# Conditioning-weight staging for the second token tile moved into the idle x buffers, with the first gate/up loads and dequantisation brought forward

A Trainium2 kernel in raw Bass, reviewed for correctness before it was run.

## The reference

~~~python
import numpy as np
import jax
import jax.numpy as jnp
def _softmax(x, axis=-1):
    return jax.nn.softmax(x, axis=axis)
def _gelu(x):
    return jax.nn.gelu(x, approximate=True)
def _silu(x):
    return jax.nn.silu(x)
def _sigmoid(x):
    return jax.nn.sigmoid(x)
def _layernorm(x, axis=-1, eps=1e-05):
    m = jnp.mean(x, axis=axis, keepdims=True)
    v = jnp.var(x, axis=axis, keepdims=True)
    return (x - m) / jnp.sqrt(v + eps)
def _scatter_add(tgt, idx, src, axis=0):
    return tgt.at[idx].add(src)
def _segment_sum(src, seg, n):
    return jax.ops.segment_sum(src, seg, n)
kernel_name = 'mk_adaln_ffn_d1_seqx_r4_b45fbd'
def setup_inputs(seed: int=0):
    np.random.seed(seed)
    _w = jnp.asarray
    def _rec_inputs():
        import jax
        import jax.numpy as jnp
        _rk = jax.random.key(seed)
        x = -0.000125 + 0.9999 * jax.random.normal(jax.random.fold_in(_rk, 1), (8, 256, 1024), jnp.float32)
        _lenS = 256 - jax.random.randint(jax.random.fold_in(_rk, 7), (8,), 0, max(1, 256 // 4) + 1, jnp.int32)
        _lenS2 = 256 - jax.random.randint(jax.random.fold_in(_rk, 8), (8,), 0, max(1, 256 // 4) + 1, jnp.int32)
        itok_B_0_23 = jax.random.randint(jax.random.fold_in(_rk, 11), (8,), 0, 24, jnp.int32)
        return (x, itok_B_0_23)
    x, itok_B_0_23 = _rec_inputs()
    def _L0_cond_setup():
        import jax, jax.numpy as jnp
        import numpy as np
        R = 16
        ALPHA = 32
        SCALING = ALPHA / R
        SLOTS = 32
        IN_F = 1024
        OUT_F = 1024
        B, T = (8, 256)
        key = jax.random.key(seed)
        k1, k2, k3, k4, k5, k6 = jax.random.split(key, 6)
        x = jax.random.normal(k1, (B, T, IN_F), dtype=jnp.float32)
        adapter_mapping = jax.random.randint(k2, (B,), 0, SLOTS, dtype=jnp.int32)
        W = jax.random.normal(k3, (OUT_F, IN_F), dtype=jnp.float32) * 0.02
        b = jax.random.normal(k4, (OUT_F,), dtype=jnp.float32) * 0.02
        lora_As = jax.random.normal(k5, (SLOTS, IN_F, R), dtype=jnp.float32) * 0.02
        lora_Bs = jax.random.normal(k6, (SLOTS, R, OUT_F), dtype=jnp.float32) * 0.02
        return {'x': x, 'adapter_mapping': adapter_mapping, 'W': W, 'b': b, 'lora_As': lora_As, 'lora_Bs': lora_Bs}
    _L0_cond_all = _L0_cond_setup()
    _L0_cond_in = {k: v for k, v in _L0_cond_all.items() if k in ('W', 'b', 'lora_As', 'lora_Bs')}
    del _L0_cond_all
    def _L0_ffn_setup():
        import jax, jax.numpy as jnp
        import numpy as np
        GROUP = 64
        def dequantize(W_q, scale, zero):
            out, half = W_q.shape
            hi = W_q >> 4 & 15
            lo = W_q & 15
            w = jnp.stack([hi, lo], axis=-1).reshape(out, half * 2).astype(scale.dtype)
            w = w.reshape(out, -1, GROUP)
            w = (w - zero[:, :, None]) * scale[:, :, None]
            return w.reshape(out, half * 2)
        key = jax.random.key(seed)
        ks = jax.random.split(key, 10)
        hidden, inter = (1024, 2752)
        B, S = (4, 256)
        x = jax.random.normal(ks[0], (B, S, hidden), dtype=jnp.float32)
        gate_Wq = jax.random.randint(ks[1], (inter, hidden // 2), 0, 64, dtype=jnp.int32)
        up_Wq = jax.random.randint(ks[2], (inter, hidden // 2), 0, 64, dtype=jnp.int32)
        down_Wq = jax.random.randint(ks[3], (hidden, inter // 2), 0, 64, dtype=jnp.int32)
        gate_scale = jax.random.uniform(ks[4], (inter, hidden // GROUP)) * 0.01 + 0.0001
        gate_zero = jax.random.uniform(ks[5], (inter, hidden // GROUP)) * 15.0
        up_scale = jax.random.uniform(ks[6], (inter, hidden // GROUP)) * 0.01 + 0.0001
        up_zero = jax.random.uniform(ks[7], (inter, hidden // GROUP)) * 15.0
        down_scale = jax.random.uniform(ks[8], (hidden, inter // GROUP)) * 0.01 + 0.0001
        down_zero = jax.random.uniform(ks[9], (hidden, inter // GROUP)) * 15.0
        return {'x': x, 'gate_Wq': gate_Wq, 'up_Wq': up_Wq, 'down_Wq': down_Wq, 'gate_scale': gate_scale, 'gate_zero': gate_zero, 'up_scale': up_scale, 'up_zero': up_zero, 'down_scale': down_scale, 'down_zero': down_zero}
    _L0_ffn_all = _L0_ffn_setup()
    _L0_ffn_in = {k: v for k, v in _L0_ffn_all.items() if k in ('gate_Wq', 'up_Wq', 'down_Wq', 'gate_scale', 'gate_zero', 'up_scale', 'up_zero', 'down_scale', 'down_zero')}
    del _L0_ffn_all
    return {'x': x, 'itok_B_0_23': itok_B_0_23, 'L0_cond_W': _L0_cond_in['W'], 'L0_cond_b': _L0_cond_in['b'], 'L0_cond_lora_As': _L0_cond_in['lora_As'], 'L0_cond_lora_Bs': _L0_cond_in['lora_Bs'], 'L0_ffn_gate_Wq': _L0_ffn_in['gate_Wq'], 'L0_ffn_up_Wq': _L0_ffn_in['up_Wq'], 'L0_ffn_down_Wq': _L0_ffn_in['down_Wq'], 'L0_ffn_gate_scale': _L0_ffn_in['gate_scale'], 'L0_ffn_gate_zero': _L0_ffn_in['gate_zero'], 'L0_ffn_up_scale': _L0_ffn_in['up_scale'], 'L0_ffn_up_zero': _L0_ffn_in['up_zero'], 'L0_ffn_down_scale': _L0_ffn_in['down_scale'], 'L0_ffn_down_zero': _L0_ffn_in['down_zero']}
def reference(x, itok_B_0_23, L0_cond_W, L0_cond_b, L0_cond_lora_As, L0_cond_lora_Bs, L0_ffn_gate_Wq, L0_ffn_up_Wq, L0_ffn_down_Wq, L0_ffn_gate_scale, L0_ffn_gate_zero, L0_ffn_up_scale, L0_ffn_up_zero, L0_ffn_down_scale, L0_ffn_down_zero):
    import jax
    import jax.numpy as jnp
    def _L0_cond_ref(x, adapter_mapping, W, b, lora_As, lora_Bs):
        import jax, jax.numpy as jnp
        import numpy as np
        R = 16
        ALPHA = 32
        SCALING = ALPHA / R
        SLOTS = 32
        IN_F = 1024
        OUT_F = 1024
        B, T = (8, 256)
        base_out = jnp.einsum('bti,oi->bto', x, W) + b
        A = lora_As[adapter_mapping]
        Bm = lora_Bs[adapter_mapping]
        lora_h = jnp.einsum('bti,bir->btr', x, A)
        lora_out = jnp.einsum('btr,bro->bto', lora_h, Bm)
        return base_out + lora_out * SCALING
    def _L0_ffn_ref(x, gate_Wq, up_Wq, down_Wq, gate_scale, gate_zero, up_scale, up_zero, down_scale, down_zero):
        import jax, jax.numpy as jnp
        import numpy as np
        GROUP = 64
        def dequantize(W_q, scale, zero):
            out, half = W_q.shape
            hi = W_q >> 4 & 15
            lo = W_q & 15
            w = jnp.stack([hi, lo], axis=-1).reshape(out, half * 2).astype(scale.dtype)
            w = w.reshape(out, -1, GROUP)
            w = (w - zero[:, :, None]) * scale[:, :, None]
            return w.reshape(out, half * 2)
        Wg = dequantize(gate_Wq, gate_scale, gate_zero)
        Wu = dequantize(up_Wq, up_scale, up_zero)
        Wd = dequantize(down_Wq, down_scale, down_zero)
        g = jnp.einsum('bsh,ih->bsi', x, Wg)
        u = jnp.einsum('bsh,ih->bsi', x, Wu)
        h = jax.nn.silu(g) * u
        return jnp.einsum('bsi,hi->bsh', h, Wd)
    x = x + _L0_ffn_ref(_L0_cond_ref(x, itok_B_0_23, L0_cond_W, L0_cond_b, L0_cond_lora_As, L0_cond_lora_Bs), L0_ffn_gate_Wq, L0_ffn_up_Wq, L0_ffn_down_Wq, L0_ffn_gate_scale, L0_ffn_gate_zero, L0_ffn_up_scale, L0_ffn_up_zero, L0_ffn_down_scale, L0_ffn_down_zero)
    return x
_drawn_inputs = setup_inputs
def setup_inputs(seed=0):
    import zlib
    import numpy as np
    out = dict(_drawn_inputs(seed))
    spreads = {}
    factors = {'L0_cond_b': 8.0}
    for name, (base, spread) in spreads.items():
        noise = np.random.default_rng([zlib.crc32(name.encode()), seed]).standard_normal(out[name].shape)
        drawn = base * np.exp(spread * noise) if base else spread * noise
        out[name] = jnp.asarray(drawn.astype(out[name].dtype))
    for name, factor in factors.items():
        out[name] = (out[name] * factor).astype(out[name].dtype)
    return out
~~~

## The kernel before

This version passed the check below.

~~~python
from contextlib import ExitStack
import concourse.bass as bass
from concourse import mybir
F32 = mybir.dt.float32
F32R = mybir.dt.float32r
I32 = mybir.dt.int32
ALU = mybir.AluOpType
ACT = mybir.ActivationFunctionType
ds = bass.ds
P = 128
D = 1024
KT = D // P
MB = KT // 2
NT = 512
BT = 256
R = 16
HALVES = 2
TN = 2
HT = TN * NT
INTER = 2752
PAIRS = INTER // (2 * P)
NPAIR = PAIRS + 1
TAIL = INTER - PAIRS * 2 * P
LASTM = TAIL - P
TAILJ = TAIL // 2
GROUPS = 16
LORA_SCALE = 2.0
SLOTS = 32
X_CHUNKS = 4
UNITS = TN * KT
GU = NPAIR * 4
UP = GU - TN
DN = TN * KT
DH = NPAIR * DN
SP_PAIR = 6
STEPS = 4 + PAIRS * SP_PAIR + 2
CR = 4
def build(nc, xT, idx, wT, bias, loraA, loraB, guq, gusz, dq, dsz, out):
    ctx = ExitStack()
    with ctx:
        def sb(name, shape, dt):
            return ctx.enter_context(nc.sbuf_tensor(name, shape, dt))
        def pb(name, shape):
            return ctx.enter_context(nc.psum_tensor(name, shape, F32))
        def sem(name):
            return ctx.enter_context(nc.semaphore(name))
        Ch = sb("Ch", [P, KT, HT], F32R)
        Cl = sb("Cl", [P, KT, HT], F32R)
        acc = sb("acc", [P, KT, HT], F32)
        Wh = sb("Wh", [P, 2, 2 * D], F32R)
        Wl = sb("Wl", [P, 2, 2 * D], F32R)
        Hh = sb("Hh", [P, 2 * TN * HT], F32R)
        Hl = sb("Hl", [P, 2 * TN * HT], F32R)
        raw = sb("raw", [P, 2, D], I32)
        sz = sb("sz", [P, 2, 2, 2, P], F32)
        rawd = sb("rawd", [P, D], I32)
        szd = sb("szd", [P, 2, D], F32)
        tmp = sb("tmp", [P, 2, D], F32)
        sg = sb("sg", [P, 2, NT], F32)
        hf = sb("hf", [P, 2, NT], F32)
        lh = sb("lh", [P, NT], F32R)
        araw = sb("araw", [P, 2, KT * R], F32)
        A = sb("A", [P, 2 * KT, 3 * R], F32R)
        unused = sb("unused", [P, 1], F32)
        bcol = sb("bcol", [P, KT], F32)
        pg = pb("pg", [P, 2, 2, NT])
        pd = pb("pd", [P, 4, NT])
        x_in = [sem(f"x_in{c}") for c in range(X_CHUNKS)]
        w_in = [sem(f"w_in{q}") for q in range(2)]
        gu_in = [sem(f"gu_in{q}") for q in range(2)]
        d_in = sem("d_in")
        a_in = sem("a_in")
        b_in = sem("b_in")
        acc_in = [sem(f"acc_in{n}") for n in range(TN)]
        bias_in = sem("bias_in")
        stored = sem("stored")
        acc_free = sem("acc_free")
        szd_zero = sem("szd_zero")
        lora_zero = sem("lora_zero")
        x_high = sem("x_high")
        a_high = sem("a_high")
        b_high = sem("b_high")
        w_high = sem("w_high")
        lh_high = sem("lh_high")
        c_high = sem("c_high")
        q_high = sem("q_high")
        h_high = sem("h_high")
        sig_done = sem("sig_done")
        set_loaded = sem("set_loaded")
        u_copied = sem("u_copied")
        x_split = sem("x_split")
        a_split = sem("a_split")
        b_split = sem("b_split")
        w_split = sem("w_split")
        lh_split = sem("lh_split")
        c_split = sem("c_split")
        gu_split = sem("gu_split")
        wd_split = sem("wd_split")
        h_split = sem("h_split")
        unpacked = sem("unpacked")
        centered = sem("centered")
        scaled = sem("scaled")
        silu_done = sem("silu_done")
        hf_done = sem("hf_done")
        added = sem("added")
        lora_mm = sem("lora_mm")
        c_mm = sem("c_mm")
        g_mm = sem("g_mm")
        u_mm = sem("u_mm")
        d_mm = sem("d_mm")
        block = ctx.enter_context(nc.Block())
        def f(ap):
            return ap.bitcast(F32)
        x_raw = [tmp[:, 0, :], tmp[:, 1, :], sg[:, :, :].rearrange("p s n -> p (s n)"),
                 hf[:, :, :].rearrange("p s n -> p (s n)")]
        def x_part(n, c):
            if n == 0 and c == 0:
                return Wl[:, 0, D:2 * D], Wl[:, 1, D:2 * D]
            return tuple(t[:, c * 2 * NT:(c + 1) * 2 * NT] for t in (Hh, Hl))
        def gu_part(t, slot, v):
            return t[:, slot, :].rearrange("p (g v n) -> p g v n", g=2, v=2)[:, :, v, :]
        def wd_part(t, tile):
            return t[:, TN * HT + tile * D:TN * HT + (tile + 1) * D]
        def h_part(t, tile, n, p0=0, p1=P):
            return t[p0:p1, tile * HT + n * NT:tile * HT + (n + 1) * NT]
        def step(j, i):
            return 4 + j * SP_PAIR + i
        @block.sync
        def _(sp):
            sp.dma_start(bcol[:, :], bias).then_inc(bias_in, 16)
            def load_gate_up(half, T, slot):
                sp.dma_start(raw[:, slot, :], guq[ds(T, 1), :, :].rearrange("t p n -> (t p) n"))\
                    .then_inc(gu_in[slot], 16)
                sp.dma_start(sz[:, slot, :, :, :].rearrange("p z g n -> p (z g n)"),
                             gusz[ds(T, 1), :, :].rearrange("t g n -> (t g) n").unsqueeze(1)
                             .broadcast_to([GROUPS, P // GROUPS, 4 * P])).then_inc(gu_in[slot], 16)
            def load_down(T):
                sp.dma_start(rawd[:, :], dq[ds(T, 1), :, :].rearrange("t p n -> (t p) n")).then_inc(d_in, 16)
                sp.dma_start(szd[:, :, :].rearrange("p z n -> p (z n)"),
                             dsz[ds(T, 1), :, :].rearrange("t g n -> (t g) n").unsqueeze(1)
                             .broadcast_to([4, P // 4, 2 * D])).then_inc(d_in, 16)
            with sp.Fori(0, HALVES) as half:
                def load_x(n, c):
                    if n > 0:
                        sp.wait_ge(x_split, half * 2 * X_CHUNKS + c + 1)
                    elif c < 2:
                        sp.wait_ge(wd_split, half * 2 * NPAIR + CR)
                    else:
                        sp.wait_ge(h_split, half * GU + CR)
                    sp.dma_start(x_raw[c], xT[ds(half * TN + n, 1), :, c * 2 * NT:(c + 1) * 2 * NT]
                                 .rearrange("t p n -> (t p) n")).then_inc(x_in[c], 16)
                def load_w(n, o):
                    i = n * KT + o
                    if i >= 2:
                        sp.wait_ge(w_split, half * UNITS + i - 1)
                    else:
                        sp.wait_ge(scaled, half * STEPS + CR)
                    sp.dma_start(f(raw[:, o % 2, :]), wT[o, :, :]).then_inc(w_in[o % 2], 16)
                def load_a(n):
                    if n > 0:
                        sp.wait_ge(a_split, half * TN + n)
                    for b in range(2):
                        sp.dma_start(araw[:, b, :], loraA[ds(adapters[n * 2 + b], 1), :, :]
                                     .rearrange("s p n -> (s p) n")).then_inc(a_in, 16)
                def load_b(n):
                    if n > 0:
                        sp.wait_ge(b_split, half * TN + n)
                    else:
                        sp.wait_ge(szd_zero, half + 1)
                    for b in range(2):
                        for r in range(0, P, 32):
                            sp.dma_start(szd[r:r + R, b, :], loraB[ds(adapters[n * 2 + b], 1), :, :]
                                         .rearrange("s p n -> (s p) n")).then_inc(b_in, 16)
                load_x(0, 0)
                load_w(0, 0)
                load_x(0, 1)
                adapters = [sp.value_load(idx[0:1, ds(half * TN * 2 + b, 1)], min_val=0, max_val=SLOTS - 1)
                            for b in range(TN * 2)]
                load_a(0)
                load_x(0, 2)
                load_x(0, 3)
                load_w(0, 1)
                load_b(0)
                for o in range(2, 4):
                    load_w(0, o)
                for c in range(X_CHUNKS):
                    load_x(1, c)
                load_a(1)
                load_b(1)
                for o in range(4, KT):
                    load_w(0, o)
                for o in range(KT):
                    load_w(1, o)
                for t in range(2):
                    sp.wait_ge(w_split, half * UNITS + UNITS - 1 + t)
                    load_gate_up(half, t, t)
                sp.wait_ge(b_split, half * TN + TN)
                load_down(0)
                sp.wait_ge(acc_free, half + 1)
                for n in range(TN):
                    sp.dma_start(acc[:, :, n * NT:(n + 1) * NT],
                                 xT[ds(half * TN + n, 1), :, :].rearrange("t p (k c) -> (t p) k c", k=KT))\
                        .then_inc(acc_in[n], 16)
                with sp.Fori(0, PAIRS) as j:
                    for t in range(2):
                        sp.wait_ge(scaled, half * STEPS + j * SP_PAIR + 2 * t + 2 + CR)
                        load_gate_up(half, j * 2 + 2 + t, t)
                    sp.wait_ge(scaled, half * STEPS + step(j, 2) + CR)
                    load_down(j + 1)
                sp.wait_ge(scaled, half * STEPS + step(PAIRS, 1) + CR)
                load_down(NPAIR)
        @block.gpsimd
        def _(pool):
            pool.memset(f(lh[:, :]), 0.0).then_inc(lora_zero, 1)
            pool.memset(f(A[:, :, :]), 0.0).then_inc(lora_zero, 1)
            pool.sem_inc(acc_free, 1)
            with pool.Fori(0, HALVES) as half:
                for n in range(TN):
                    for q in range(2):
                        pool.wait_ge(added, half * DH + PAIRS * DN + n * KT + (q + 1) * 4 + CR)
                        pool.wait_ge(added, CR)
                        pool.dma_start(out[ds(half * TN + n, 1), :, q * 4 * NT:(q + 1) * 4 * NT]
                                       .rearrange("t p (k c) -> (t p) k c", k=4),
                                       acc[:, q * 4:(q + 1) * 4, n * NT:(n + 1) * NT]).then_inc(stored, 16)
                pool.wait_ge(stored, (half + 1) * 64)
                pool.sem_inc(acc_free, 1)
            pool.wait_ge(stored, HALVES * 64)
        @block.scalar
        def _(act):
            act.wait_ge(lora_zero, 2)
            act.activation(unused[0:1, :], f(lh[0:1, 0:1]), ACT.Sigmoid).then_inc(set_loaded, 1)
            act.wait_ge(set_loaded, 1)
            def round_to(dst, src, done, by=1):
                act.activation(dst, src, ACT.Copy).then_inc(done, by)
            with act.Fori(0, HALVES) as half:
                def round_x(n, c):
                    if n == 0:
                        if c == 0:
                            act.wait_ge(g_mm, half * GU + CR)
                        elif c == 1:
                            act.wait_ge(d_mm, half * DH + CR)
                    elif c == 1:
                        act.wait_ge(c_mm, half * UNITS + KT)
                    act.wait_ge(x_in[c], (half * TN + n + 1) * 16)
                    round_to(x_part(n, c)[0], x_raw[c], x_high)
                def round_w(n, o):
                    i = n * KT + o
                    if i >= 2:
                        act.wait_ge(c_mm, half * UNITS + i - 1)
                    elif i == 0:
                        act.wait_ge(g_mm, half * GU + CR)
                    act.wait_ge(w_in[o % 2], (half * KT + i // 2 + 1) * 16)
                    round_to(Wh[:, o % 2, 0:D], f(raw[:, o % 2, :]), w_high)
                def round_a(n):
                    if n > 0:
                        act.wait_ge(lora_mm, half * TN + n)
                    act.wait_ge(a_in, (half * TN + n + 1) * 32)
                    round_to(A[:, :, 0:R], araw[:, :, :].rearrange("p b (k r) -> p (b k) r", r=R), a_high)
                def round_b(n):
                    act.wait_ge(b_in, (half * TN + n + 1) * 128)
                    for b in range(2):
                        round_to(Wh[:, b, D:2 * D], szd[:, b, :], b_high)
                def evac(n, o):
                    act.wait_ge(c_mm, half * UNITS + n * KT + o + 1)
                    act.activation(Ch[:, o, n * NT:(n + 1) * NT], pd[:, o % 4, :], ACT.Identity,
                                   bias=bcol[:, o:o + 1]).then_inc(c_high, 1)
                def evac_lora(n):
                    act.wait_ge(lora_mm, half * TN + n + 1)
                    for r, of in ((0, 0), (64, 0), (96, 32)):
                        act.activation(lh[r:r + R, :].rearrange("p (b n) -> p b n", b=2), pg[of:of + R, 0, :, 0:BT],
                                       ACT.Copy, scale=LORA_SCALE).then_inc(lh_high, 1)
                round_x(0, 0)
                round_w(0, 0)
                round_x(0, 1)
                round_a(0)
                round_x(0, 2)
                round_x(0, 3)
                round_w(0, 1)
                round_b(0)
                evac_lora(0)
                act.wait_ge(bias_in, 16)
                for o in range(KT - 2):
                    round_w(0, o + 2)
                    evac(0, o)
                    if o == 3:
                        round_x(1, 0)
                        round_a(1)
                evac(0, KT - 2)
                round_w(1, 0)
                for c in range(1, X_CHUNKS):
                    round_x(1, c)
                evac(0, KT - 1)
                round_w(1, 1)
                round_b(1)
                evac_lora(1)
                for o in range(KT - 2):
                    round_w(1, o + 2)
                    evac(1, o)
                evac(1, KT - 2)
                def round_q(v, dst, src):
                    act.wait_ge(scaled, half * STEPS + v + 1 + CR)
                    round_to(dst, src, q_high, 2)
                def round_gate_up(v0, t):
                    for v in range(2):
                        round_q(v0 + v, gu_part(Wh, t, v), tmp[:, v, :].rearrange("p (g n) -> p g n", g=2))
                def sigmoid(j, u):
                    act.wait_ge(g_mm, half * GU + j * 4 + u + 1 + CR)
                    act.activation(sg[:, u % 2, :], pg[:, u % 2, 0, :], ACT.Sigmoid).then_inc(sig_done, 1)
                def round_h(j, u):
                    act.wait_ge(hf_done, half * GU + j * 4 + u + 1)
                    round_to(h_part(Hh, u // 2, u % 2), hf[:, u % 2, :], h_high)
                for g in range(2):
                    act.wait_ge(c_mm, half * UNITS + UNITS - 1 + g)
                    for v in range(2):
                        act.wait_ge(scaled, half * STEPS + v + 1 + CR)
                        round_to(gu_part(Wh, 0, v)[:, g, :], tmp[:, v, g * NT:(g + 1) * NT], q_high)
                evac(1, KT - 1)
                round_gate_up(2, 1)
                with act.Fori(0, PAIRS) as j:
                    act.wait_ge(d_mm, half * DH + j * DN + CR)
                    round_q(step(j, 0), wd_part(Hh, 0), tmp[:, 0, :])
                    sigmoid(j, 0)
                    round_h(j, 0)
                    round_q(step(j, 1), wd_part(Hh, 1), tmp[:, 1, :])
                    sigmoid(j, 1)
                    round_h(j, 1)
                    act.wait_ge(u_mm, half * UP + j * 4 + 2)
                    round_gate_up(step(j, 2), 0)
                    sigmoid(j, 2)
                    round_h(j, 2)
                    sigmoid(j, 3)
                    round_h(j, 3)
                    act.wait_ge(u_mm, half * UP + j * 4 + 4)
                    round_gate_up(step(j, 4), 1)
                j = PAIRS
                act.wait_ge(d_mm, half * DH + j * DN + CR)
                round_q(step(j, 0), wd_part(Hh, 0), tmp[:, 0, :])
                sigmoid(j, 0)
                round_h(j, 0)
                round_q(step(j, 1), wd_part(Hh, 1), tmp[:, 1, :])
                sigmoid(j, 1)
                round_h(j, 1)
                for n in range(TN):
                    act.wait_ge(g_mm, half * GU + j * 4 + 2 + n + 1 + CR)
                    act.activation(sg[0:LASTM, n, :], pg[0:LASTM, n, 0, :], ACT.Sigmoid).then_inc(sig_done, 1)
                    act.activation(hf[0:LASTM, n, :], pg[LASTM:P, n, 0, :], ACT.Copy).then_inc(u_copied, 1)
                    act.wait_ge(hf_done, half * GU + j * 4 + 2 + n + 1)
                    round_to(h_part(Hh, 1, n, 0, LASTM), hf[0:LASTM, n, :], h_high)
        @block.vector
        def _(dve):
            dve.sem_inc(scaled, CR)
            dve.sem_inc(wd_split, CR)
            dve.sem_inc(added, CR)
            dve.sem_inc(h_split, CR)
            dve.memset(szd[:, :, :], 0.0).then_inc(szd_zero, 1)
            def low(dst, src, high, done, by=1):
                dve.tensor_tensor(dst, src, high, ALU.subtract).then_inc(done, by)
            with dve.Fori(0, HALVES) as half:
                def dequantise(v, parts, zeros, scales, shape, q, tmp_read):
                    dve.wait_ge(*tmp_read)
                    for i, (p0, p1, packed, high) in enumerate(parts):
                        dst = tmp[p0:p1, q, :].bitcast(I32)
                        if high:
                            ins = dve.tensor_scalar(dst, packed, 4, 15, ALU.arith_shift_right, ALU.bitwise_and)
                        else:
                            ins = dve.tensor_scalar(dst, packed, 15, None, ALU.bitwise_and)
                        if i == len(parts) - 1:
                            ins.then_inc(unpacked, 1)
                    dve.wait_ge(unpacked, half * STEPS + v + 1)
                    dve.tensor_tensor(shape(tmp[:, q, :]), shape(tmp[:, q, :].bitcast(I32)), zeros, ALU.subtract)\
                       .then_inc(centered, 1)
                    dve.wait_ge(centered, half * STEPS + v + 1)
                    dve.tensor_tensor(shape(tmp[:, q, :]), shape(tmp[:, q, :]), scales, ALU.mult).then_inc(scaled, 1)
                def dequantise_gate_up(v, slot, nib, landed, tmp_read):
                    if nib == 0:
                        dve.wait_ge(gu_in[slot], landed)
                    zs = [sz[:, slot, i, :, :].unsqueeze(2).broadcast_to([P, 2, MB, P]) for i in range(2)]
                    dequantise(v, [(0, P, raw[:, slot, :], nib == 0)], zs[0], zs[1],
                               lambda a: a.rearrange("p (g m c) -> p g m c", g=2, m=MB), nib, tmp_read)
                def low_gate_up(v, t, nib):
                    dve.wait_ge(q_high, half * 2 * STEPS + 2 * v + 2)
                    low(gu_part(Wl, t, nib), tmp[:, nib, :].rearrange("p (g n) -> p g n", g=2),
                        f(gu_part(Wh, t, nib)), gu_split, 2)
                def low_wd(v, tile):
                    dve.wait_ge(q_high, half * 2 * STEPS + 2 * v + 2)
                    low(wd_part(Hl, tile), tmp[:, tile, :], f(wd_part(Hh, tile)), wd_split)
                def flat(a):
                    return a
                def low_x(n, c):
                    dve.wait_ge(x_high, half * 2 * X_CHUNKS + n * X_CHUNKS + c + 1)
                    high, rest = x_part(n, c)
                    low(rest, x_raw[c], f(high), x_split)
                def low_w(n, o):
                    dve.wait_ge(w_high, half * UNITS + n * KT + o + 1)
                    low(Wl[:, o % 2, 0:D], f(raw[:, o % 2, :]), f(Wh[:, o % 2, 0:D]), w_split)
                def low_a(n):
                    dve.wait_ge(a_high, half * TN + n + 1)
                    low(A[:, :, 2 * R:3 * R], araw[:, :, :].rearrange("p b (k r) -> p (b k) r", r=R),
                        f(A[:, :, 0:R]), a_split)
                def low_b(n):
                    dve.wait_ge(b_high, (half * TN + n + 1) * 2)
                    low(Wh[64:64 + R, :, D:2 * D], szd[64:64 + R, :, :], f(Wh[64:64 + R, :, D:2 * D]), b_split)
                def low_lora(n):
                    dve.wait_ge(lh_high, (half * TN + n + 1) * 3)
                    dve.scalar_tensor_tensor(lh[32:32 + R, :].rearrange("p (b n) -> p b n", b=2),
                                             pg[0:R, 0, :, 0:BT], LORA_SCALE,
                                             f(lh[0:R, :]).rearrange("p (b n) -> p b n", b=2),
                                             op0=ALU.mult, op1=ALU.subtract).then_inc(lh_split, 1)
                def low_c(n, o):
                    dve.wait_ge(c_high, half * UNITS + n * KT + o + 1)
                    dve.scalar_tensor_tensor(Cl[:, o, n * NT:(n + 1) * NT], pd[:, o % 4, :],
                                             bcol[:, o:o + 1], f(Ch[:, o, n * NT:(n + 1) * NT]),
                                             op0=ALU.add, op1=ALU.subtract).then_inc(c_split, 1)
                low_x(0, 0)
                low_w(0, 0)
                low_x(0, 1)
                low_a(0)
                low_x(0, 2)
                low_x(0, 3)
                low_w(0, 1)
                low_b(0)
                low_lora(0)
                for o in range(KT - 2):
                    low_w(0, o + 2)
                    low_c(0, o)
                    if o == 3:
                        low_x(1, 0)
                        low_a(1)
                low_c(0, KT - 2)
                low_w(1, 0)
                for c in range(1, X_CHUNKS):
                    low_x(1, c)
                low_c(0, KT - 1)
                low_w(1, 1)
                low_b(1)
                low_lora(1)
                for o in range(KT - 3):
                    low_w(1, o + 2)
                    low_c(1, o)
                low_w(1, KT - 1)
                first = (half * NPAIR + 1) * 32
                dequantise_gate_up(0, 0, 0, first, (x_split, half * 2 * X_CHUNKS + X_CHUNKS + 1))
                dequantise_gate_up(1, 0, 1, first, (x_split, half * 2 * X_CHUNKS + X_CHUNKS + 2))
                low_c(1, KT - 3)
                for g in range(2):
                    for v in range(2):
                        dve.wait_ge(q_high, half * 2 * STEPS + g * 2 + v + 1)
                        low(gu_part(Wl, 0, v)[:, g, :], tmp[:, v, g * NT:(g + 1) * NT],
                            f(gu_part(Wh, 0, v)[:, g, :]), gu_split)
                low_c(1, KT - 2)
                low_c(1, KT - 1)
                dequantise_gate_up(2, 1, 0, first, (gu_split, half * 2 * GU + 3))
                dequantise_gate_up(3, 1, 1, first, (gu_split, half * 2 * GU + 4))
                low_gate_up(2, 1, 0)
                low_gate_up(3, 1, 1)
                def make_h(j, u):
                    s = u % 2
                    dve.wait_ge(sig_done, half * GU + j * 4 + u + 1)
                    dve.tensor_tensor(sg[:, s, :], pg[:, s, 0, :], sg[:, s, :], ALU.mult).then_inc(silu_done, 1)
                    dve.wait_ge(u_mm, half * UP + j * 4 + u + 1)
                    dve.wait_ge(silu_done, half * GU + j * 4 + u + 1)
                    dve.tensor_tensor(hf[:, s, :], pg[:, s, 1, :], sg[:, s, :], ALU.mult).then_inc(hf_done, 1)
                def low_h(j, u):
                    dve.wait_ge(h_high, half * GU + j * 4 + u + 1)
                    low(h_part(Hl, u // 2, u % 2), hf[:, u % 2, :], f(h_part(Hh, u // 2, u % 2)), h_split)
                def add(j, n, m):
                    i = n * KT + m
                    if m == 0:
                        dve.wait_ge(acc_in[n], (half + 1) * 16)
                    dve.wait_ge(d_mm, half * DH + j * DN + i + 1 + CR)
                    a = acc[:, m, n * NT:(n + 1) * NT]
                    dve.tensor_tensor(a, a, pd[:, i % 4, :], ALU.add).then_inc(added, 1)
                with dve.Fori(0, PAIRS) as j:
                    dve.wait_ge(d_in, (half * (NPAIR + 1) + j + 1) * 32)
                    dequantise(step(j, 0), [(0, P, rawd[:, :], True)], szd[:, 0, :], szd[:, 1, :], flat, 0,
                               (gu_split, half * 2 * GU + j * 8 + 6))
                    low_wd(step(j, 0), 0)
                    make_h(j, 0)
                    low_h(j, 0)
                    dequantise(step(j, 1), [(0, P, rawd[:, :], False)], szd[:, 0, :], szd[:, 1, :], flat, 1,
                               (gu_split, half * 2 * GU + j * 8 + 8))
                    low_wd(step(j, 1), 1)
                    make_h(j, 1)
                    low_h(j, 1)
                    landed = (half * NPAIR + j + 2) * 32
                    dequantise_gate_up(step(j, 2), 0, 0, landed, (wd_split, half * 2 * NPAIR + 2 * j + 1 + CR))
                    dequantise_gate_up(step(j, 3), 0, 1, landed, (wd_split, half * 2 * NPAIR + 2 * j + 2 + CR))
                    low_gate_up(step(j, 2), 0, 0)
                    low_gate_up(step(j, 3), 0, 1)
                    dequantise_gate_up(step(j, 4), 1, 0, landed, (gu_split, half * 2 * GU + j * 8 + 10))
                    dequantise_gate_up(step(j, 5), 1, 1, landed, (gu_split, half * 2 * GU + j * 8 + 12))
                    make_h(j, 2)
                    low_h(j, 2)
                    make_h(j, 3)
                    low_h(j, 3)
                    for n in range(TN):
                        for m in range(KT):
                            add(j, n, m)
                            if n == 0 and m < 2:
                                low_gate_up(step(j, 4 + m), 1, m)
                j = PAIRS
                dve.wait_ge(d_in, (half * (NPAIR + 1) + j + 1) * 32)
                dequantise(step(j, 0), [(0, TAILJ, rawd[0:TAILJ, :], True), (TAILJ, P, rawd[TAILJ:P, :], False)],
                           szd[:, 0, :], szd[:, 1, :], flat, 0, (gu_split, half * 2 * GU + 2 * GU - 2))
                low_wd(step(j, 0), 0)
                make_h(j, 0)
                low_h(j, 0)
                dve.wait_ge(d_in, (half * (NPAIR + 1) + j + 2) * 32)
                dequantise(step(j, 1), [(0, P, rawd[:, :], False)], szd[:, 0, :], szd[:, 1, :], flat, 1,
                           (gu_split, half * 2 * GU + 2 * GU))
                low_wd(step(j, 1), 1)
                make_h(j, 1)
                low_h(j, 1)
                dve.wait_ge(scaled, half * STEPS + STEPS + CR)
                dve.memset(szd[:, :, :], 0.0).then_inc(szd_zero, 1)
                for n in range(TN):
                    i = half * GU + j * 4 + 2 + n + 1
                    dve.wait_ge(sig_done, i)
                    dve.tensor_tensor(sg[0:LASTM, n, :], pg[0:LASTM, n, 0, :], sg[0:LASTM, n, :], ALU.mult)\
                       .then_inc(silu_done, 1)
                    dve.wait_ge(silu_done, i)
                    dve.wait_ge(u_copied, half * TN + n + 1)
                    dve.tensor_tensor(hf[0:LASTM, n, :], hf[0:LASTM, n, :], sg[0:LASTM, n, :], ALU.mult)\
                       .then_inc(hf_done, 1)
                    dve.wait_ge(h_high, i)
                    low(h_part(Hh, 1, n, LASTM, P), hf[0:LASTM, n, :], f(h_part(Hh, 1, n, 0, LASTM)), h_split)
                for n in range(TN):
                    for m in range(KT):
                        add(j, n, m)
        @block.tensor
        def _(pe):
            pe.sem_inc(d_mm, CR)
            pe.sem_inc(g_mm, CR)
            with pe.Fori(0, HALVES) as half:
                def lora_in(n, c):
                    for k in (2 * c, 2 * c + 1):
                        for b in range(2):
                            cols = slice((k % 2) * NT + b * BT, (k % 2) * NT + (b + 1) * BT)
                            xh, xl = (t[:, cols] for t in x_part(n, c))
                            pe.matmul(pg[0:3 * R, 0, b, 0:BT], A[:, b * KT + k, :], xh, start=(k == 0), stop=False)
                            last = pe.matmul(pg[0:3 * R, 0, b, 0:BT], A[:, b * KT + k, :], xl, start=False,
                                             stop=(k == KT - 1))
                    return last
                def lora_out(m):
                    for b in range(2):
                        pe.matmul(pd[:, m % 4, b * BT:(b + 1) * BT], Wh[:, b, D + m * P:D + (m + 1) * P],
                                  lh[:, b * BT:(b + 1) * BT], start=False, stop=False)
                def cond_unit(n, m, c):
                    for k in (2 * c, 2 * c + 1):
                        wh, wl = (t[:, m % 2, k * P:(k + 1) * P] for t in (Wh, Wl))
                        xh, xl = (t[:, (k % 2) * NT:(k % 2 + 1) * NT] for t in x_part(n, c))
                        if k == KT - 1:
                            lora_out(m)
                        pe.matmul(pd[:, m % 4, :], wh, xh, start=(k == 0), stop=False)
                        pe.matmul(pd[:, m % 4, :], wh, xl, start=False, stop=False)
                        last = pe.matmul(pd[:, m % 4, :], wl, xh, start=False, stop=(k == KT - 1))
                    return last
                def unit_may_start(n, m):
                    i = n * KT + m
                    if i < 4:
                        pe.wait_ge(added, half * DH + i - 3 + CR)
                    else:
                        pe.wait_ge(c_split, half * UNITS + i - 3)
                    pe.wait_ge(w_split, half * UNITS + i + 1)
                for n in range(TN):
                    def x_ready(c):
                        pe.wait_ge(x_split, half * 2 * X_CHUNKS + n * X_CHUNKS + c + 1)
                    def lora_may_start():
                        pe.wait_ge(h_split, half * GU + CR)
                        pe.wait_ge(a_split, half * TN + n + 1)
                    unit_may_start(n, 0)
                    x_ready(0)
                    cond_unit(n, 0, 0)
                    if n == 0:
                        x_ready(1)
                        cond_unit(n, 0, 1)
                        lora_may_start()
                        lora_in(n, 0)
                        lora_in(n, 1)
                    else:
                        lora_may_start()
                        lora_in(n, 0)
                        x_ready(1)
                        cond_unit(n, 0, 1)
                        lora_in(n, 1)
                    x_ready(2)
                    lora_in(n, 2)
                    x_ready(3)
                    lora_in(n, 3).then_inc(lora_mm, 1)
                    cond_unit(n, 0, 2)
                    unit_may_start(n, 1)
                    for c in range(2):
                        cond_unit(n, 1, c)
                    pe.wait_ge(b_split, half * TN + n + 1)
                    pe.wait_ge(lh_split, half * TN + n + 1)
                    cond_unit(n, 0, 3).then_inc(c_mm, 1)
                    for c in range(2, 4):
                        last = cond_unit(n, 1, c)
                    last.then_inc(c_mm, 1)
                    for m in range(2, KT):
                        unit_may_start(n, m)
                        for c in range(X_CHUNKS):
                            last = cond_unit(n, m, c)
                        last.then_inc(c_mm, 1)
                def project(j, t, n, g):
                    o = pg[:, n, g, :]
                    for k in range(KT):
                        if g == 0 and n == 0 and k % MB == 0:
                            pe.wait_ge(gu_split, half * 2 * GU + j * 8 + t * 4 + (k // MB + 1) * 2)
                        wh, wl = (w[:, t, g * D + k * P:g * D + (k + 1) * P] for w in (Wh, Wl))
                        cs = slice(n * NT, (n + 1) * NT)
                        pe.matmul(o, wh, Ch[:, k, cs], start=(k == 0), stop=False)
                        pe.matmul(o, wh, Cl[:, k, cs], start=False, stop=False)
                        last = pe.matmul(o, wl, Ch[:, k, cs], start=False, stop=(k == KT - 1))
                    return last
                def gate_up_unit(j, t, n):
                    u = t * TN + n
                    pe.wait_ge(h_split, half * GU + j * 4 + u - 1 + CR)
                    if t == 0:
                        pe.wait_ge(c_split, half * UNITS + (n + 1) * KT)
                    project(j, t, n, 0).then_inc(g_mm, 1)
                    project(j, t, n, 1).then_inc(u_mm, 1)
                def down(j, terms):
                    for n in range(TN):
                        pe.wait_ge(h_split, half * GU + j * 4 + 3 + n + CR)
                        if n == 0:
                            pe.wait_ge(wd_split, half * 2 * NPAIR + j * 2 + 2 + CR)
                        for m in range(KT):
                            i = n * KT + m
                            pe.wait_ge(added, half * DH + j * DN + i - 3 + CR)
                            for a, (w, h, tile) in enumerate(terms):
                                lo = TN * HT + tile * D + m * P
                                last = pe.matmul(pd[:, i % 4, :], w[:, lo:lo + P], h_part(h, tile, n),
                                                 start=(a == 0), stop=(a == len(terms) - 1))
                            last.then_inc(d_mm, 1)
                with pe.Fori(0, PAIRS) as j:
                    for t in range(2):
                        for n in range(TN):
                            gate_up_unit(j, t, n)
                    down(j, [(w, h, t) for t in range(2) for w, h in ((Hh, Hh), (Hh, Hl), (Hl, Hh))])
                j = PAIRS
                for n in range(TN):
                    gate_up_unit(j, 0, n)
                for n in range(TN):
                    pe.wait_ge(h_split, half * GU + j * 4 + 2 + n - 1 + CR)
                    project(j, 1, n, 0).then_inc(g_mm, 1)
                down(j, [(Hh, Hh, 0), (Hh, Hl, 0), (Hl, Hh, 0), (Hh, Hh, 1), (Hl, Hh, 1)])
def kernel(x, itok_B_0_23, L0_cond_W, L0_cond_b, L0_cond_lora_As, L0_cond_lora_Bs,
           L0_ffn_gate_Wq, L0_ffn_up_Wq, L0_ffn_down_Wq, L0_ffn_gate_scale, L0_ffn_gate_zero,
           L0_ffn_up_scale, L0_ffn_up_zero, L0_ffn_down_scale, L0_ffn_down_zero):
    import numpy as np
    import concourse.bacc as bacc
    from concourse.bass_utils import run_bass_kernel_spmd
    def c_rows(a):
        a = a.reshape(*a.shape[:-1], GROUPS, MB, 8, 2)
        lead = tuple(range(a.ndim - 4))
        return a.transpose(*lead, *(len(lead) + i for i in (3, 1, 0, 2)))
    def inter_tiles(a):
        main = a[:PAIRS * 2 * P].reshape(PAIRS, P, 2, -1).transpose(0, 2, 1, 3).reshape(2 * PAIRS, P, -1)
        tail = a[PAIRS * 2 * P:].reshape(TAILJ, 2, -1)
        return [*main, np.concatenate([tail[:, 0], tail[:P - TAILJ, 1]]), tail[P - TAILJ:, 1]]
    def gate_up(g, u):
        g, u = inter_tiles(g), inter_tiles(u)
        last = np.concatenate([g[-1], u[-1]])
        return np.stack([np.stack([a, b]) for a, b in zip(g[:-1], u[:-1])] + [np.stack([last, last])])
    x = np.asarray(x)
    xT = x.reshape(HALVES * TN, NT, KT, P).transpose(0, 3, 2, 1).reshape(HALVES * TN, P, KT * NT)
    W = np.asarray(L0_cond_W)
    wT = c_rows(W.T).reshape(KT, P, 2 * MB, P).transpose(2, 1, 0, 3).reshape(KT, P, D)
    bias = c_rows(np.asarray(L0_cond_b)).reshape(KT, P).T
    loraA = np.asarray(L0_cond_lora_As).reshape(SLOTS, KT, P, R).transpose(0, 2, 1, 3).reshape(SLOTS, P, KT * R)
    loraB = c_rows(np.asarray(L0_cond_lora_Bs)).reshape(SLOTS, R, D)
    guq = gate_up(np.asarray(L0_ffn_gate_Wq), np.asarray(L0_ffn_up_Wq))
    guq = guq.reshape(-1, 2, P, GROUPS, MB, 8).transpose(0, 3, 5, 1, 4, 2).reshape(-1, P, D)
    gz = gate_up(np.asarray(L0_ffn_gate_zero), np.asarray(L0_ffn_up_zero))
    gs = gate_up(np.asarray(L0_ffn_gate_scale), np.asarray(L0_ffn_up_scale))
    gusz = np.stack([gz, gs], axis=1).transpose(0, 4, 1, 2, 3).reshape(-1, GROUPS, 4 * P)
    dqT = np.asarray(L0_ffn_down_Wq).T
    tail = dqT[PAIRS * P:]
    dq = np.concatenate([dqT[:PAIRS * P].reshape(PAIRS, P, D),
                         np.concatenate([tail, tail[:P - TAILJ]])[None],
                         np.concatenate([tail[P - TAILJ:], tail[P - TAILJ:]])[None]])
    z, s = np.asarray(L0_ffn_down_zero).T, np.asarray(L0_ffn_down_scale).T
    zs = np.stack([z, s], axis=1).reshape(-1, 2 * D)
    t = 4 * PAIRS
    dsz = np.concatenate([zs[:t].reshape(PAIRS, 4, 2 * D), np.stack([zs[t], zs[t + 1], zs[t + 2], zs[t]])[None],
                          np.stack([zs[t + 1], zs[t + 2], zs[t + 1], zs[t + 2]])[None]])
    nc = bacc.Bacc("TRN2", target_bir_lowering=False, num_devices=1)
    arrays = {"xT": xT, "idx": np.asarray(itok_B_0_23).reshape(1, -1), "wT": wT, "bias": bias, "loraA": loraA,
              "loraB": loraB, "guq": guq, "gusz": gusz, "dq": dq, "dsz": dsz}
    arrays = {n: np.ascontiguousarray(a) for n, a in arrays.items()}
    args = [nc.dram_tensor(n, a.shape, mybir.dt.from_np(a.dtype), kind="ExternalInput").ap()
            for n, a in arrays.items()]
    out = nc.dram_tensor("outT", xT.shape, F32, kind="ExternalOutput").ap()
    build(nc, *args, out)
    r = run_bass_kernel_spmd(nc, [arrays], core_ids=[0])
    y = r.results[0]["outT"].reshape(HALVES * TN, P, KT, NT)
    return y.transpose(0, 3, 2, 1).reshape(x.shape)
~~~

## The change

The change frees the two `raw` slots earlier. From the third weight block of the second token tile on, the conditioning weights land in `sg` and `hf`, whose x chunks have been split by then. The first two gate/up tiles can therefore be fetched into `raw` while the conditioning projection is still running. The vector engine dequantises the first tile's two nibbles between weight splits, so the FFN starts with less waiting.

~~~diff
--- before.py
+++ after.py
@@ -112,8 +112,10 @@
         def f(ap):
             return ap.bitcast(F32)
         x_raw = [tmp[:, 0, :], tmp[:, 1, :], sg[:, :, :].rearrange("p s n -> p (s n)"),
                  hf[:, :, :].rearrange("p s n -> p (s n)")]
+        def w_raw(n, o):
+            return f(raw[:, o % 2, :]) if n < TN - 1 or o < 2 else x_raw[2 + o % 2]
         def x_part(n, c):
             if n == 0 and c == 0:
                 return Wl[:, 0, D:2 * D], Wl[:, 1, D:2 * D]
             return tuple(t[:, c * 2 * NT:(c + 1) * 2 * NT] for t in (Hh, Hl))
@@ -150,13 +152,15 @@
                     sp.dma_start(x_raw[c], xT[ds(half * TN + n, 1), :, c * 2 * NT:(c + 1) * 2 * NT]
                                  .rearrange("t p n -> (t p) n")).then_inc(x_in[c], 16)
                 def load_w(n, o):
                     i = n * KT + o
-                    if i >= 2:
+                    if n == TN - 1 and o in (2, 3):
+                        sp.wait_ge(x_split, half * 2 * X_CHUNKS + n * X_CHUNKS + o + 1)
+                    elif i >= 2:
                         sp.wait_ge(w_split, half * UNITS + i - 1)
                     else:
                         sp.wait_ge(scaled, half * STEPS + CR)
-                    sp.dma_start(f(raw[:, o % 2, :]), wT[o, :, :]).then_inc(w_in[o % 2], 16)
+                    sp.dma_start(w_raw(n, o), wT[o, :, :]).then_inc(w_in[o % 2], 16)
                 def load_a(n):
                     if n > 0:
                         sp.wait_ge(a_split, half * TN + n)
                     for b in range(2):
@@ -188,13 +192,15 @@
                 load_a(1)
                 load_b(1)
                 for o in range(4, KT):
                     load_w(0, o)
-                for o in range(KT):
+                for o in range(4):
                     load_w(1, o)
                 for t in range(2):
-                    sp.wait_ge(w_split, half * UNITS + UNITS - 1 + t)
+                    sp.wait_ge(w_split, half * UNITS + KT + 1 + t)
                     load_gate_up(half, t, t)
+                for o in range(4, KT):
+                    load_w(1, o)
                 sp.wait_ge(b_split, half * TN + TN)
                 load_down(0)
                 sp.wait_ge(acc_free, half + 1)
                 for n in range(TN):
@@ -249,9 +255,9 @@
                         act.wait_ge(c_mm, half * UNITS + i - 1)
                     elif i == 0:
                         act.wait_ge(g_mm, half * GU + CR)
                     act.wait_ge(w_in[o % 2], (half * KT + i // 2 + 1) * 16)
-                    round_to(Wh[:, o % 2, 0:D], f(raw[:, o % 2, :]), w_high)
+                    round_to(Wh[:, o % 2, 0:D], w_raw(n, o), w_high)
                 def round_a(n):
                     if n > 0:
                         act.wait_ge(lora_mm, half * TN + n)
                     act.wait_ge(a_in, (half * TN + n + 1) * 32)
@@ -391,9 +397,9 @@
                     high, rest = x_part(n, c)
                     low(rest, x_raw[c], f(high), x_split)
                 def low_w(n, o):
                     dve.wait_ge(w_high, half * UNITS + n * KT + o + 1)
-                    low(Wl[:, o % 2, 0:D], f(raw[:, o % 2, :]), f(Wh[:, o % 2, 0:D]), w_split)
+                    low(Wl[:, o % 2, 0:D], w_raw(n, o), f(Wh[:, o % 2, 0:D]), w_split)
                 def low_a(n):
                     dve.wait_ge(a_high, half * TN + n + 1)
                     low(A[:, :, 2 * R:3 * R], araw[:, :, :].rearrange("p b (k r) -> p (b k) r", r=R),
                         f(A[:, :, 0:R]), a_split)
@@ -433,16 +439,15 @@
                 low_c(0, KT - 1)
                 low_w(1, 1)
                 low_b(1)
                 low_lora(1)
-                for o in range(KT - 3):
+                first = (half * NPAIR + 1) * 32
+                for o in range(KT - 2):
                     low_w(1, o + 2)
                     low_c(1, o)
-                low_w(1, KT - 1)
-                first = (half * NPAIR + 1) * 32
-                dequantise_gate_up(0, 0, 0, first, (x_split, half * 2 * X_CHUNKS + X_CHUNKS + 1))
-                dequantise_gate_up(1, 0, 1, first, (x_split, half * 2 * X_CHUNKS + X_CHUNKS + 2))
-                low_c(1, KT - 3)
+                    if o in (2, 3):
+                        dequantise_gate_up(o - 2, 0, o - 2, first,
+                                           (x_split, half * 2 * X_CHUNKS + X_CHUNKS + o - 1))
                 for g in range(2):
                     for v in range(2):
                         dve.wait_ge(q_high, half * 2 * STEPS + g * 2 + v + 1)
                         low(gu_part(Wl, 0, v)[:, g, :], tmp[:, v, g * NT:(g + 1) * NT],
~~~

## The check

The check is the build for the chip, then a run in the instruction-level simulator with its race detector on. The run must end, and the outputs must be finite and agree with the reference within bounds. The ways it can end:

A. it passes
B. a data race: two accesses to the same memory (SBUF, PSUM or DRAM) that nothing orders, a PSUM bank conflict among them
C. a semaphore race: a wait that different increments can meet, or an increment or clear that is not ordered with a wait and can change what the wait sees
D. deadlock or hang: instructions wait on each other for ever, whether the build finds the cycle, the simulator stops, or the run times out
E. NaN or inf turns up in an output or on the way
F. wrong values: finite, but they differ from the reference by more than the check allows
G. a read of memory that was never written or still holds another tile's data, or an access out of bounds
H. the build refuses the kernel: no space, an operand or instruction that the hardware rules do not allow, or a check of the builder such as low-precision accumulation
I. the chip stops the program with an error

## The review, before the run

Constants used: KT=8, UNITS=16, X_CHUNKS=4, STEPS=66, NPAIR=11. Counts below are for half 0.

**`raw` handed to gate/up.** The last conditioning weights in `raw` are now (1,0) and (1,1), units 8 and 9. `sp.wait_ge(w_split, half * UNITS + KT + 1 + t)` waits for 9 and 10, so each slot's split is done. ScalarE's read precedes the split through `w_high`. Safe. `sz` was last read in the previous half, earlier in VectorE order.

**`sg` and `hf` as weight buffers.** `load_w(1,2)` waits for `x_split` 7, which is `low_x(1,2)`, the last reader of `sg`. `load_w(1,3)` waits for 8, the last reader of `hf`. Loads (1,4) to (1,7) wait for `w_split` 11 to 14, each the split two units back. All are correct as buffer hand-offs.

Afterwards `sigmoid` writes `sg` behind `g_mm`. That sits behind PE's `gu_split` wait, whose increments follow `low_w(1,7)` in VectorE order. `hf` is next written by VectorE itself, in `make_h` behind its own `silu_done` wait, whose increment comes after `low_w(1,7)`. Safe.

**`tmp`.** The moved dequantise steps wait for `x_split` 5 and 6, the splits of x(1,0) and x(1,1). Step 0 also waits for `gu_in[0]` ≥ 32, which is both DMAs. `unpacked`, `centered` and `scaled` still advance 0, 1, 2, 3. Safe.

**Deadlock.** SyncE issues the gate/up loads after `w_split` 10, and VectorE first needs them after `low_w(1,4)`. That split needs `load_w(1,4)`, which needs only `w_split` 11. `low_c(1,5)` inside the loop needs `evac(1,5)`, which ScalarE reaches before its `scaled` waits. No cycle found.

**`w_in`, the semaphore of the weight loads.** Before the change, every load with i ≥ 2 waited for the split of unit i−2. That split implied that the previous DMA on the same `w_in[o % 2]` had been waited for. The new branch replaces this wait for o = 2 and 3 by an x-buffer wait, so each parity has to be checked.

- Even, (1,0) then (1,2): VectorE runs `low_w(1, 0)` before `low_x(1,2)`. `x_split` 7 therefore implies `w_high` 9, and so ScalarE's wait for `w_in[0]` ≥ 80. Ordered.
- Odd, (1,1) then (1,3): VectorE runs `for c in range(1, X_CHUNKS): low_x(1, c)`, then `low_c(0, KT - 1)`, then `low_w(1, 1)`. ScalarE has the same order: `round_x(1,3)`, `evac(0, KT - 1)`, `round_w(1, 1)`. `x_split` 8 says nothing about load (1,1).

So SyncE may issue load (1,3) on `w_in[1]` while load (1,1) is still in flight, before ScalarE has passed its wait. With i = 9 that wait is (9//2+1)·16 = 80. Four earlier loads give 64, and the missing 16 can come from (1,1), from (1,3), or from some of each.

The Trainium skill's DMA page (DMA: Bandwidth & Descriptors) describes this hazard. Two DMAs in flight on one semaphore can satisfy a threshold before the first has landed, and an issuing engine's completions are not FIFO.

Timing probably hides it. `round_x(1,1)` waits for `c_mm` 8, a whole PE unit after `w_split` 8 released load (1,1), so values would likely be right. Nothing in the dependence graph forces that order, though. The rest of the kernel avoids the pattern: `x_in` has one semaphore per chunk, `acc_in` one per tile, and grouped loads are awaited by their full total.

**Later `w_in` waits.** (1,5) waits for `w_split` 12, which implies 96 was consumed. Later loads and the next half are ordered again.

**Shapes, numerics, space.** The `sg` and `hf` views are [128, 1024] float32, matching `wT[o]`. The arithmetic is unchanged, and no new buffer or PSUM use appears.

Least trust: the wait in `load_w` for (1,3) against `round_w(1,1)` on `w_in[1]`. A detector that models DMAs of one queue as completing in order would let it pass. One that credits only certain increments might instead report the unordered write and read of `raw[:, 1, :]`.

Chances: A 0.22, B 0.07, C 0.64, D 0.02, E 0.005, F 0.02, G 0.01, H 0.01, I 0.005.

Forecast: C

## The result

The version failed with a semaphore race.

~~~text
SemaphoreRace: SP (I-286) increments semaphore 105:w_in1 from 80 to 96 and is not ordered after Activation (I-601)'s wait for it >= 80, which can be met by SP (I-278) (incremented it to 80) and also by this update: on hardware the wait may pass after either.
~~~

## The repair

A later version passed the same check. Against the failing version:

~~~diff
--- before.py
+++ after.py
@@ -66,7 +66,7 @@
         pg = pb("pg", [P, 2, 2, NT])
         pd = pb("pd", [P, 4, NT])
         x_in = [sem(f"x_in{c}") for c in range(X_CHUNKS)]
-        w_in = [sem(f"w_in{q}") for q in range(2)]
+        w_in = [sem(f"w_in{q}") for q in range(4)]
         gu_in = [sem(f"gu_in{q}") for q in range(2)]
         d_in = sem("d_in")
         a_in = sem("a_in")
@@ -115,6 +115,10 @@
                  hf[:, :, :].rearrange("p s n -> p (s n)")]
         def w_raw(n, o):
             return f(raw[:, o % 2, :]) if n < TN - 1 or o < 2 else x_raw[2 + o % 2]
+        def w_landed(half, n, o):
+            if n < TN - 1 or o < 2:
+                return w_in[o % 2], (half * (MB + 1) + n * MB + o // 2 + 1) * 16
+            return w_in[2 + o % 2], (half * (MB - 1) + o // 2) * 16
         def x_part(n, c):
             if n == 0 and c == 0:
                 return Wl[:, 0, D:2 * D], Wl[:, 1, D:2 * D]
@@ -159,7 +163,7 @@
                         sp.wait_ge(w_split, half * UNITS + i - 1)
                     else:
                         sp.wait_ge(scaled, half * STEPS + CR)
-                    sp.dma_start(w_raw(n, o), wT[o, :, :]).then_inc(w_in[o % 2], 16)
+                    sp.dma_start(w_raw(n, o), wT[o, :, :]).then_inc(w_landed(half, n, o)[0], 16)
                 def load_a(n):
                     if n > 0:
                         sp.wait_ge(a_split, half * TN + n)
@@ -255,7 +259,7 @@
                         act.wait_ge(c_mm, half * UNITS + i - 1)
                     elif i == 0:
                         act.wait_ge(g_mm, half * GU + CR)
-                    act.wait_ge(w_in[o % 2], (half * KT + i // 2 + 1) * 16)
+                    act.wait_ge(*w_landed(half, n, o))
                     round_to(Wh[:, o % 2, 0:D], w_raw(n, o), w_high)
                 def round_a(n):
                     if n > 0:
~~~

## Which parts matter

Each of these was run through the same check:

- only the part of the repair at lines 69 to 69 (from `w_in = [sem(f"w_in{q}") for q in range(2)]`) of the failing version: failed with a semaphore race, as before
- only the part of the repair at lines 118 to 118 (from `def x_part(n, c):`) of the failing version: failed with a semaphore race, as before
- the repair without its part at lines 69 to 69 (from `w_in = [sem(f"w_in{q}") for q in range(2)]`) of the failing version: was refused by the build ("IndexError: list index out of range /   line 134, in build: @block.sync /   line 201, in _: load_w(1, o)")
- the repair without its part at lines 162 to 162 (from `sp.dma_start(w_raw(n, o), wT[o, :, :]).then_inc(w_in[o % 2], 16)`) of the failing version: failed with a semaphore race, as before
- the repair without its part at lines 258 to 258 (from `act.wait_ge(w_in[o % 2], (half * KT + i // 2 + 1) * 16)`) of the failing version: deadlocked ("DeadlockException: Deadlock detected! / simulate(): machine quiescent with 44 timeline(s) still parked — deadlock: /   core 0 I-1992: parked on DeviceAcquire { device: Engine { engine: PE, component: WAIT_STAGE }, role: OTHER, parts: DeviceParts { mask: 65535, mode: 0 } }")

## Why

The fault is in `load_w`. Its new branch for `n == TN - 1 and o in (2, 3)` replaces the `w_split` wait with a wait on `x_split`. The load still ends in `.then_inc(w_in[o % 2], 16)`.

Count `w_in[1]` in the first trip of `half`. Loads (0,1), (0,3), (0,5) and (0,7) take it to 64, (1,1) takes it to 80, and (1,3) takes it to 96. `round_w(1, 1)` has i = 9 and waits for (9 // 2 + 1) · 16 = 80. By these values I-278 is load (1,1), I-286 is load (1,3), and I-601 is the wait in `round_w(1, 1)`.

Before the change, load (1,3) waited for `w_split` ≥ 10. That is the split of unit (1,1), which follows ScalarE's wait for 80.

Now load (1,3) waits for `x_split` ≥ 4 + 3 + 1 = 8, which is `low_x(1, 3)`. VectorE runs `low_x(1, 3)`, then `low_c(0, KT - 1)`, then `low_w(1, 1)`. ScalarE likewise runs `round_x(1, 3)`, then `evac(0, KT - 1)`, then `round_w(1, 1)`. Reaching `x_split` 8 therefore does not show that the wait for 80 has passed. Increments from (1,3) can help to meet a wait meant for (1,1), which is what the message says.

The even pair is ordered. `low_w(1, 0)` stands before `low_x(1, 2)`, so `x_split` 7 implies that the wait on `w_in[0]` for 80 has passed.

The repair gives the loads into `sg` and `hf` their own two semaphores. Load (1,3) now raises `w_in[3]`. `w_in[1]` stops at 80 until the second half, whose `load_w(0, 1)` waits for `scaled` ≥ 70, the end of the first half's dequantisation.

The counts fit. Each `raw` semaphore takes MB + 1 = 5 loads per half and each new one takes MB − 1 = 3. Load (1,5) still waits for `w_split` 12, behind the wait for (1,3). This is a cure, because no later load can contribute to the wait for 80.

The runs of parts show that the repair's pieces depend on each other:

- The longer list alone, or `w_landed` alone, leaves the race, because no increment moves.
- Without the longer list, the build stops with an IndexError at `load_w(1, o)`.
- Without the change to the DMA's increment, (1,3) still raises `w_in[1]`, and the race remains.
- Without the change to ScalarE's wait, the run deadlocks. `round_w(1, 2)` waits for `w_in[0]` ≥ (10 // 2 + 1) · 16 = 96, but in this half `w_in[0]` stops at 80.

The order in that deadlock, read from the code, is as follows. SyncE's next increment of `w_in[0]` is `load_w(0, 0)` of the second trip. In code order it stands after `load_w(1, 4)`, which waits for `w_split` 11. That split is `low_w(1, 2)`, which waits for `w_high` 11, and ScalarE raises it only after the wait it is stuck in. The quoted message names only a parked PE instruction.

`w_landed` was not left out alone in any run. The earlier gate/up loads, the moved `dequantise_gate_up` calls and `w_raw` are unchanged by the repair, and the full repair passes with them.

A smaller repair would keep the `w_split` ≥ i − 1 wait beside the `x_split` wait for o = 3. Not run. It would tie load (1,3) to the split of (1,1). The evidence does not settle what that costs in time.

## On a chip

It could do harm: the Trainium skill's page on DMA bandwidth and descriptors says that two DMAs in flight on one semaphore can satisfy a threshold before the first has landed, and reports stale data from this on trn2. Here ScalarE would round parts of `raw[:, 1, :]` that still hold the block of (0,7), putting wrong high parts in `Wh` with no error. No run shows it happening: load (1,3) is released only after `round_x(1, 1)` has waited for `c_mm` 8, so (1,1) has probably had time to land.

## The review in hindsight

The forecast was right, in both the letter and the cause. The deciding step was asking what the replaced `w_split` wait had also guaranteed: "That split implied that the previous DMA on the same `w_in[o % 2]` had been waited for." The two parities were then checked separately against the statement order of VectorE and ScalarE. This cleared (1,0)/(1,2) and left (1,1)/(1,3) open.

Its arithmetic, 64 from four earlier loads and a wait for 80, matches the values in the tool's message. The buffer hand-offs it called safe are left as they were in the version that passed. The 0.22 left for a pass rested on the doubt that a detector might treat DMAs of one queue as completing in order, and this one does not.

## What to carry to other kernels

When a change replaces the wait in front of a DMA, list everything the old wait ordered: the buffer's last reader, and also the consumer's wait on the semaphore that the DMA raises. Loads that share a counting semaphore and are awaited one by one need each new increment to come after the previous wait on it has passed, or after the loads which that wait counts are known to have landed, even when their destinations differ. If the loads are meant to overlap, give each in-flight buffer its own semaphore, and change the increments and the wait thresholds together.
